# A change to a kernel

A Trainium2 kernel in raw Bass. Each change is traced through the code before it is run; then its result is given, and at the end why.

## The inputs

From the reference program:

~~~python
kernel_name = 'mk_recurrent_d2_jaxref_r8_d5fcc0'
~~~

The reference program's inputs, by name, type and shape:

~~~text
L0_attn_x: float32 [8, 256, 128]
L0_attn_W_in: float32 [256, 128]
L0_attn_W_conv: float32 [128, 1, 4]
L0_attn_b_conv: float32 [128]
L0_attn_W_xproj: float32 [32, 128]
L0_attn_W_dt: float32 [128, 128]
L0_attn_b_dt: float32 [128]
L0_attn_A_log: float32 [128, 16]
L0_attn_ln_gamma: float32 [128]
L0_attn_ln_beta: float32 [128]
L0_attn_W_out: float32 [128, 128]
L0_attn_b_out: float32 [128]
L0_ffn_Wr: float32 [128, 8]
L0_ffn_br: float32 [8]
L0_ffn_ln_g: float32 [128]
L0_ffn_ln_b: float32 [128]
L0_ffn_W1: float32 [8, 128, 512]
L0_ffn_b1: float32 [8, 512]
L0_ffn_W2: float32 [8, 512, 128]
L0_ffn_b2: float32 [8, 128]
L1_attn_in_proj_w: float32 [512, 128]
L1_attn_conv_w: float32 [256, 1, 4]
L1_attn_conv_b: float32 [256]
L1_attn_x_proj_w: float32 [192, 64]
L1_attn_dt_proj_w: float32 [256, 16]
L1_attn_dt_proj_b: float32 [256]
L1_attn_A_log: float32 [256, 16]
L1_attn_Dskip: float32 [256]
L1_attn_out_proj_w: float32 [128, 256]
L1_ffn_w_router: float32 [128, 8]
L1_ffn_w_gating: float32 [128, 8]
L1_ffn_w_gate: float32 [8, 128, 512]
L1_ffn_w_up: float32 [8, 128, 512]
L1_ffn_w_down: float32 [8, 512, 128]
~~~

## The kernel

This version passes the check below. Parts that the changes do not touch are left out, as marked.

~~~python
import concourse.bass as bass
from concourse import mybir
from contextlib import ExitStack
F32 = mybir.dt.float32
F32R = mybir.dt.float32r
ALU = mybir.AluOpType
ACT = mybir.ActivationFunctionType
AXX = mybir.AxisListType.X
B, L, D = 8, 256, 128
NB = 2
T = NB * L
PAIRS = B // NB
TT = T // 128
E, FT = 8, 4
UNITS = E * FT
N = 16
KC = 4
J1 = 2
C1 = J1 * N
Y_BANK, OUT_BANK, HID_BANK, DRIVE_BANK, UP_BANK, DX_BANK, HEAD_BANK = 0, 1, 2, 4, 5, 6, 7
# ... lines 21 to 23 left out
ROWS = 4
# ... lines 25 to 34 left out
NT = PAIRS * TT
BLOCK = 256
BLOCKS = (B * L - E) // BLOCK + E
PACK = dict(w1=FT * 128, w2=FT * D, b1=FT, b2=D)
PACK_COLS = sum(PACK.values())
ROUTE = dict(before=128, iota=NT * E, steps=E * E, blocks=BLOCKS * E, lane=1)
PE0 = {1: "xin", 9: "z", 13: "dt", 15: "row"}
# ... lines 42 to 50 stand in the diff
ACT1 = {5: "xn", 7: "xnT", 10: "lexp", 14: "row0", 17: "cwT", 19: "dt0", 22: "row1", 25: "dt1", 27: "ln", 29: "hand xr",
        30: "dec0"}
DVE1 = {1: "stat1", 2: "var1", 4: "xn", 9: "lmax", 11: "soft1", 12: "soft2", 13: "soft3", 21: "rest0", 26: "rest1",
# ... lines 54 to 59 stand in the diff
DECAYS1 = [[c for c in range(2, C1) if FT * e + 3 <= SCAN1[c] <= FT * e + 6] for e in range(E)]
PLACE = [k % SIX for k in range(UNITS - FT)] + [0, 1, 4, 5]
# ... lines 62 to 67 left out
DVE_TAIL_LAST = {27: "y", 29: "yn1 yn2", 31: "yn"}
PE_TAIL_LAST = {28: "y"}
# ... lines 70 to 87 stand in the diff
def cb_before(g):
    earlier = [n for n in range(min(g, PAIRS * N)) if CB_OF[n] == (CB_OF[g] if g < PAIRS * N else g - PAIRS * N)]
    return earlier[-1] if earlier else None
def cb_use(g):
    return CB_OF[:g + 1].count(CB_OF[g])
EARLY = dict(ident=128, vec0=V0_COLS, w_in0=2 * D, w_r0=E, w_dt0=D, w_row0=96, vec1=V1_COLS)
LATER = dict(w_out0=D, w_in1=2 * J1 * 128, w_r1=2 * E, w_row1=J1 * 96, w_out1=J1 * D)
SETUP_DVE = 16
def now(slots, u):
    if isinstance(slots, dict):
        return slots.get(u, "").split()
    return [c for c, at in enumerate(slots) if at == u]
def steps(slots):
    return " ".join(slots.values()).split()
# ... lines 102 to 104 left out
def pair_tail(own, last, s):
    i, u = divmod(s, UNITS)
# ... lines 107 to 113 stand in the diff
    return HID_BANK + STREAM.index(item) % HIDS
def stream_before(item, extras):
    items = [k for k in STREAM if extras or isinstance(k, int)]
    at, bank = STREAM.index(item), stream_bank(item)
    earlier = [k for k in items if stream_bank(k) == bank and STREAM.index(k) < at]
    return earlier[-1] if earlier else None
def up_bank(u):
    return Y_BANK if u >= LATE and u % 2 == 0 else UP_BANK
def up_before(u):
    earlier = [k for k in range(u) if up_bank(k) == up_bank(u)]
    return earlier[-1] if earlier else None
def freed(k, pair):
    earlier = [n for n in range(k) if PLACE[n] == PLACE[k]]
# ... lines 127 to 133 left out
        self.sem, self.per0, self.per1, self.start = sem, per0, per1, start
    def at0(self, i, n):
        return i * self.per0 + n + self.start
    def at1(self, i, n):
        return i * self.per1 + n + self.start + PAIRS * self.per0
class Chain:
    def __init__(self, eng, sem):
        self.eng, self.sem, self.n = eng, sem, 0
# ... lines 142 to 145 left out
def build(nc, x, out, x1, crow, cwrow, sorted_in, sorted_out, w):
    ctx = ExitStack()
    with ctx:
        sb = lambda name, shape, dt=F32: ctx.enter_context(nc.sbuf_tensor(name, shape, dt))
# ... lines 150 to 152 left out
        def sig(name, per0=1, per1=1, start=1):
            signals.append(Signal(ctx.enter_context(nc.semaphore(name)), per0, per1, start))
            return signals[-1]
        bank = [ctx.enter_context(nc.psum_tensor(f"bank{k}", [128, 512], F32)) for k in range(8)]
        brb, bout = sb("brb", [128, E]), sb("bout", [128, D])
        w_dt1 = sb("w_dt1", [64, J1 * 128])
# ... lines 159 to 163 left out
        ident, vec0, vec1, w_in0, w_r0, w_dt0, w_row0 = (part[n] for n in ("ident", "vec0", "vec1", "w_in0", "w_r0", "w_dt0", "w_row0"))
        later, part = parts("later", LATER)
        w_out0, w_in1, w_r1, w_row1 = (part[n] for n in ("w_out0", "w_in1", "w_r1", "w_row1"))
# ... lines 167 to 178 left out
        xt, xn = sb("xt", [128, TT, D]), sb("xn", [128, TT, D])
# ... lines 180 to 194 left out
        xs = sb("xs", [128, J1, T])
        sz = sb("sz", [128, J1, T])
        lg, lexp = sb("lg", [128, 2 * TT, E]), sb("lexp", [128, 2 * TT, E])
        lmax, lsum, linv = sb("lmax", [128, 2 * TT]), sb("lsum", [128, 2 * TT]), sb("linv", [128, 2 * TT])
        cw = sb("cw", [128, TT, E])
        cwT = sb("cwT", [E, T])
        sp_e, sp_u = sb("sp_e", [128, J1, T]), sb("sp_u", [128, J1, T])
        sp_x = sb("sp_x", [128, J1, T])
        sp_l = sp_u
        conv, th = sp_e[:, J1 - 1:, :], sp_x[:, J1 - 1, :]
        rows = sb("rows", [96, J1, T])
# ... lines 206 to 214 left out
        CB = sb("CB", [128, ROWS, 2, T])
# ... lines 216 to 239 left out
        xr, so = sb("xr", [128, TT, D]), sb("so", [128, TT, D])
# ... lines 241 to 260 left out
        blk_down, blk_out_ready = sig("blk_down", start=0), sig("blk_out_ready", start=0)
        wd_in = [sig(f"wd_in{e}", start=0) for e in range(E)]
        wu_in = sig("wu_in", start=0)
        cv_in, cv_step, cv_ready = sig("cv_in", start=0), sig("cv_step", start=0), sig("cv_ready", start=0)
        setup_act, setup_dve = sig("setup_act", start=0), sig("setup_dve", start=0)
        dve_step, pool_step, act_step = (ctx.enter_context(nc.semaphore(n)) for n in ("dve_step", "pool_step", "act_step"))
        x_in, r_in, x_out = sig("x_in", 0, 16, 0), sig("r_in", 16, 16, 0), sig("x_out", 16, 16, 0)
        rows_out = sig("rows_out", 32, 32 * J1)
        cb_in = [sig(f"cb_in{k}", 0, 32 * (C1 // ROWS), 0) for k in range(ROWS)]
        cb0_in = [sig(f"cb0_in{k}", start=0) for k in range(CB_RING)]
        cw_out = sig("cw_out", 0, 16)
        cw_in = [sig(f"cw_in{k}", 0, 16 * (E // CWR), 0) for k in range(CWR)]
        var_ready, rstd_ready = sig("var_ready", 0, 1), sig("rstd_ready", 0, 1)
        shift_ready = sig("shift_ready", 0, 1)
        xn_ready = sig("xn_ready")
        head_ps = sig("head_ps", len(BANK0), len(BANK1))
        head_read = sig("head_read", len(BANK0), len(BANK1))
# ... lines 278 to 280 left out
        sp_u_ready, sp_c_ready, sp_x_ready = (sig(n, 1, J1) for n in ("sp_u_ready", "sp_c_ready", "sp_x_ready"))
        sp_l_ready = sig("sp_l_ready")
        xh_ready, xl_ready, xr_ready = sig("xh_ready", 0, 1), sig("xl_ready", 0, 1), sig("xr_ready", 0, 1)
        delta_ready, dx_ready = sig("delta_ready", 1, J1), sig("dx_ready", 1, J1)
        kept_ready = sig("kept_ready", 0, 1)
        drive_ready, decay_ready = sig("drive_ready", N, C1), sig("decay_ready", N, C1)
# ... lines 287 to 290 left out
        yfT_ready, yf_ps, tg_ready, g_ready = sig("yfT_ready", 0, 1), sig("yf_ps", 0, 1), sig("tg_ready"), sig("g_ready", 1, 1, 2)
# ... lines 292 to 296 left out
        def x_tile(q):
            return x_cols[q]
# ... lines 299 to 309 left out
        def by_batch(ap):
            return ap.rearrange("p (b l) -> p b l", b=NB)
# ... lines 312 to 324 stand in the diff
            return ap.rearrange("p (k a) -> p k a", a=1).to_broadcast((128, ap.shape[1], E))
        def col0(name, k=0):
            return vec0[:, V0[name] + k:V0[name] + k + 1]
        def col1(name, k=0):
            return vec1[:, V1[name] + k:V1[name] + k + 1]
        @block.sync
        def _(sp):
# ... lines 332 to 342 left out
            def load_x(j):
                sp.wait_ge(xn_ready.sem, xn_ready.at1(j, 0))
                sp.wait_ge(x_out.sem, x_out.at0(j + 1, 0))
                sp.dma_start(xt[:, :, :], tokens(x1, j)).then_inc(x_in.sem, 16)
            def load_cb0(g):
                if g % N == 0:
                    sp.wait_ge(rows_out.sem, rows_out.at0(g // N, 32))
                if cb_before(g) is not None:
                    sp.wait_ge(state_used.sem, state_used.at0(0, cb_before(g) + 1))
# ... lines 352 to 357 stand in the diff
                    sp.wait_ge(state_used.sem, state_used.at1(j, c - ROWS + 1))
                m, n = c // N, c % N
                for h in range(2):
                    src = crow[j % 2, m, N * h + n:N * h + n + 1, :, :].rearrange("n k t -> n (k t)")
                    dst = CB[64 * h:64 * h + 64, c % ROWS, :, :].rearrange("p k t -> p (k t)")
                    sp.dma_start(dst, src.to_broadcast((64, 2 * T))).then_inc(cb_in[c % ROWS].sem, 16)
            def send_rows(j, layer, m):
                sp.wait_ge(*(use0(head_read, j, "row") if layer == 0 else use1(head_read, j, f"row{m}")))
# ... lines 366 to 373 stand in the diff
                        sp.wait_ge(scattered[k].sem, scattered[k].at0(0, 16 * PAIRS))
                if b >= 2:
                    sp.wait_ge(blk_turned.sem, blk_turned.at0(0, b - 1))
                src = sorted_in[BLOCK * b:BLOCK * b + BLOCK, :].rearrange("(k p) d -> p k d", p=128)
                sp.dma_start(blk_x[:, b % 2, :, :], src).then_inc(blk_in[b % 2].sem, 16)
            def store_block(b):
                sp.wait_ge(blk_out_ready.sem, blk_out_ready.at0(0, b + 1))
                dst = sorted_out[BLOCK * b:BLOCK * b + BLOCK, :].rearrange("(k p) d -> p k d", p=128)
                sp.dma_start(dst, blk_out[:, b % 2, :, :]).then_inc(blk_out_done[b % 2].sem, 16)
            def load_cw(j, e):
                if j == 0 and e == 0:
# ... lines 385 to 396 stand in the diff
                sp.dma_start(tokens(x1 if layer == 0 else out, i), so_tile(i) if layer == 0 else so[:, :, :]).then_inc(x_out.sem, 16)
            def load_residual(i, layer):
                at = out_ready.at0 if layer == 0 else out_ready.at1
                sp.wait_ge(out_ready.sem, at(i, 0))
                sp.dma_start(xr[:, :, :], tokens(x if layer == 0 else x1, i)).then_inc(r_in.sem, 16)
# ... lines 402 to 411 left out
            sp.dma_start(w_dt1[:, :], w["w_dt1"]).then_inc(late_in.sem, 16)
            sp.dma_start(later[:, :], w["later"]).then_inc(late_in.sem, 16)
            for k in range(KC):
                dst = w_cv[:, k, :] if k < KC - 1 else xw[:, 0, 0:J1 * 128]
                sp.dma_start(dst, w["conv1"][k:k + 1, :].to_broadcast((128, J1 * 128))).then_inc(cv_in.sem, 16)
# ... lines 417 to 419 left out
            for s in range(PAIRS * UNITS):
# ... lines 421 to 426 left out
                for b in now(STORE_AT, s):
# ... lines 428 to 434 stand in the diff
                        send_cw(0)
                    if step in ("row0", "row1"):
# ... lines 437 to 451 stand in the diff
                if s == DOWN_AT[-1] + 6:
                    sp.wait_ge(blk_down.sem, blk_down.at0(0, BLOCKS))
                for e in range(E):
                    if s == (DOWN_AT[-1] + 6 + e if e < 6 else 3 * UNITS + 2 + e):
                        if e == 6:
                            sp.wait_ge(yT_ready.sem, yT_ready.at0(3, 0))
# ... lines 458 to 471 stand in the diff
                        load_x(i + 2)
# ... lines 473 to 492 left out
        def _(dve):
# ... lines 494 to 599 left out
            def form_delta(at, k, m, tiles_, decayed):
                dve.wait_ge(sp_l_ready.sem, at(sp_l_ready, 1))
                dve.wait_ge(sp_x_ready.sem, at(sp_x_ready, tiles_))
                dve.wait_ge(decay_ready.sem, decayed)
                v.tensor_tensor(delta[:, k, :], sp_x[:, m, :], sp_l[:, m, :], ALU.add).then_inc(delta_ready.sem, 1)
# ... lines 605 to 654 left out
            def gated0(i):
                dve.wait_ge(g_ready.sem, g_ready.at0(i, 1))
                dve.wait_ge(s_read.sem, s_read.at0(i, 1))
                for k in range(TT):
                    here = so_tile(i)[:, k, :]
                    last = v.scalar_tensor_tensor(out=here, in0=tg[:, k, :], scalar=hp[:, TT * i + k:TT * i + k + 1], in1=here,
                                                  op0=ALU.mult, op1=ALU.mult)
                last.then_inc(gated.sem, 1)
            def slot0(s):
# ... lines 664 to 674 left out
                for k in now(GATE_AT, s):
# ... lines 676 to 682 stand in the diff
                    tail(i, name)
                if u == LATE - 1:
                    gated0(i)
            def head1(name, j):
                m = tile_of(name)
                if name == "stat1":
# ... lines 689 to 697 left out
                if name == "lmax":
# ... lines 699 to 701 left out
                    v.tensor_tensor(lg[:, :, :], lps, over_e(lmax[:, :]), ALU.subtract).then_inc(head_read.sem, 1)
# ... lines 703 to 707 left out
                if name == "soft2":
                    step(v.tensor_tensor(cw[:, :, :], lexp[:, 0:TT, :], lexp[:, TT:, :], ALU.mult))
                    step(v.tensor_reduce(lsum[:, 0:TT], cw[:, :, :], AXX, ALU.add))
                    step(v.tensor_scalar(lsum[:, 0:TT], lsum[:, 0:TT], 1e-9, None, ALU.add))
                if name == "soft3":
                    step(v.reciprocal(linv[:, 0:TT], lsum[:, 0:TT]))
                    v.tensor_tensor(cw[:, :, :], cw[:, :, :], over_e(linv[:, 0:TT]), ALU.mult).then_inc(choice_ready.sem, 1)
# ... lines 715 to 724 stand in the diff
            def finish_hidden(i, u):
# ... lines 726 to 728 left out
                v.tensor_tensor(hid[:, u % 2, :], sg[:, PLACE[u], :], bank[up_bank(u)][:, :], ALU.mult).then_inc(hid_ready.sem, 1)
            def finish_y(i, m):
# ... lines 731 to 733 left out
                if m == 1:
                    dve.wait_ge(yT_ready.sem, yT_ready.at1(i, 2))
                    dve.wait_ge(yz_ready.sem, yz_ready.at1(i, 1))
# ... lines 737 to 744 stand in the diff
                    if k > 0:
# ... lines 746 to 834 left out
        def _(pool):
# ... lines 836 to 918 left out
            def slot0(s):
                i, u = divmod(s, UNITS)
                for g in now(CH0, s - 1):
# ... lines 922 to 928 stand in the diff
                for b in now(PACK_AT, s):
                    load_pack(b)
                for k in now(GATHER_AT, s):
                    fetch(k)
                for k in now(GATED_AT, s - 1):
                    add_residual(so_tile(k), in0(k))
            def add_residual(tile, at):
                pool.wait_ge(gated.sem, at(gated, 1))
                pool.wait_ge(r_in.sem, at(r_in, 16))
                p.tensor_tensor(tile, tile, xr[:, :, :], ALU.add).then_inc(out_ready.sem, 1)
# ... lines 939 to 1003 left out
        def _(act):
            a = nc.scalar
            step = Chain(act, act_step)
            hb = bank[HEAD_BANK]
# ... lines 1008 to 1010 left out
            def shifted(dst, src, root_, shift_, ready, done):
                act.wait_ge(*ready)
                for k in range(TT):
                    last = a.activation(dst[:, k, :], src[:, k, :], ACT.Identity, bias=shift_[:, k:k + 1], scale=root_[:, k:k + 1])
                last.then_inc(done.sem, 1)
# ... lines 1016 to 1020 left out
            def copy_x(q):
                act.wait_ge(xnT_ps.sem, xnT_ps.at0(0, q + 1))
                a.activation(x_tile(q), bank[HID_BANK + q % 2][:, :], ACT.Copy).then_inc(xnT_read.sem, 1)
            def first_tap(m, col, at_pad, at_delta):
                act.wait_ge(*at_pad)
# ... lines 1026 to 1036 stand in the diff
            def head0(name, j):
                if name == "xin":
                    act.wait_ge(*use0(head_ps, j, "xin"))
                    a.activation(xpad[:, 0, :, KC - 1:], by_batch(hb[:, :]), ACT.Copy).then_inc(head_read.sem, 1)
                    first_tap(0, col0, use0(head_read, j, "xin"), delta_ready.at0(j, 0))
                if name == "th":
                    act.wait_ge(conv_ready.sem, conv_ready.at0(j, 1))
                    act.wait_ge(sp_l_ready.sem, sp_l_ready.at0(j, 0))
# ... lines 1045 to 1051 stand in the diff
                    a.activation(warm[:, :], ones[:, :], ACT.Exp)
                if name == "row":
                    act.wait_ge(*use0(head_ps, j, "row"))
                    act.wait_ge(rows_out.sem, rows_out.at0(j, 0))
                    a.activation(rows[:, 0, :], hb[0:96, :], ACT.Copy).then_inc(head_read.sem, 1)
            def head1(name, j):
                m = tile_of(name)
                if name == "xn":
                    act.wait_ge(x_in.sem, x_in.at1(j, 16))
                    act.wait_ge(head_ps.sem, head_ps.at1(j, 0))
                    act.wait_ge(shift_ready.sem, shift_ready.at1(j, 1))
                    for k in range(TT):
                        last = a.activation(xn[:, k, :], xt[:, k, :], ACT.Identity, bias=shift[:, k:k + 1], scale=rstd[:, k:k + 1])
                    last.then_inc(xn_ready.sem, 1)
                if name == "xnT":
                    act.wait_ge(*use1(head_ps, j, "xnT"))
                    act.wait_ge(xr_ready.sem, xr_ready.at1(j, 0))
                    act.wait_ge(xl_ready.sem, xl_ready.at1(j, 0))
                    a.activation(XNT, by_batch(hb[:, :]), ACT.Copy).then_inc(head_read.sem, 1)
                if name in ("xs0", "xs1"):
# ... lines 1072 to 1074 left out
                    a.activation(xs[:, m, :], extra_bank(j, f"xi{m}"), ACT.Silu, bias=col1("bconv", m)).then_inc(head_read.sem, 1)
                if name == "xr":
                    act.wait_ge(yT_ready.sem, yT_ready.at1(j, 0 if first_pair(j) else -1))
                    act.wait_ge(xw_ready.sem, xw_ready.at1(j, 0))
                    a.activation(by_batch(XR[:, :]), XNT, ACT.Copy).then_inc(xr_ready.sem, 1)
                if name == "lexp":
                    act.wait_ge(*use1(head_read, j, "logits"))
                    a.activation(lexp[:, 0:TT, :], lg[:, 0:TT, :], ACT.Exp)
                    a.activation(lexp[:, TT:, :], lg[:, TT:, :], ACT.Exp, scale=1.0 / GATE_TEMP).then_inc(lexp_ready.sem, 1)
                if name in ("sz0", "sz1"):
                    act.wait_ge(*use1(head_ps, j, f"z{m}"))
                    act.wait_ge(kept_ready.sem, kept_ready.at1(j, 0))
                    a.activation(sz[:, m, :], extra_bank(j, f"z{m}"), ACT.Silu).then_inc(head_read.sem, 1)
# ... lines 1088 to 1110 stand in the diff
                a.activation(by_batch(XH[:, :]), XNT, ACT.Copy).then_inc(xh_ready.sem, 1)
            def keep(i):
                act.wait_ge(*use1(head_read, i, "xi1"))
                act.wait_ge(s_ps.sem, s_ps.at1(i, 0))
                for m in range(J1):
                    a.activation(xd[:, m, :], xs[:, m, :], ACT.Identity, scale=col1("dskip", m))
                act.wait_ge(*use1(head_read, i, "z1"))
                act.wait_ge(yz_ready.sem, yz_ready.at1(i, 0))
                a.activation(szm[:, :, :], sz[:, :, :], ACT.Copy, scale=0.5).then_inc(kept_ready.sem, 1)
            def exponential(at, c, m, negA, free):
                act.wait_ge(delta_ready.sem, at(delta_ready, m + 1))
# ... lines 1122 to 1149 left out
            def tanh0(i):
# ... lines 1151 to 1153 left out
                for k in range(TT):
                    last = a.activation(tg[:, k, :], got[:, k, :], ACT.Tanh, scale=hp[:, TT * i + k:TT * i + k + 1])
                last.then_inc(tg_ready.sem, 1)
            def slot0(s):
# ... lines 1158 to 1160 left out
                        decay0(g + AHEAD)
                for b in now(TAKE_AT, s):
# ... lines 1163 to 1169 stand in the diff
                for k in now(TANH_AT, s):
                    tanh0(k)
                for e in now(SPLIT_AT, s):
                    split_high(e)
            def silu(i, u):
                act.wait_ge(hid_ps.sem, hid_ps.at1(i, u + 1))
                act.wait_ge(hid_ready.sem, hid_ready.at1(i, freed(u, i)))
# ... lines 1177 to 1185 stand in the diff
                    if e in EXTRA and i + 1 < PAIRS:
                        head1({"x": "xs", "z": "sz"}[EXTRA[e][0]] + EXTRA[e][-1], i + 1)
                    for f in range(FT):
                        silu(i, u + f)
                    if u > 0 and late:
# ... lines 1191 to 1207 left out
            first_late = lambda u: None
# ... lines 1209 to 1247 left out
        def _(pe):
            t = nc.tensor
            hb = bank[HEAD_BANK]
            def transposes(dst, src, done):
# ... lines 1252 to 1259 stand in the diff
                if q >= 2:
                    pe.wait_ge(xnT_read.sem, xnT_read.at0(0, q - 1))
                transposes(bank[HID_BANK + q % 2], lambda k: x_rows[:, q, k, :], xnT_ps)
            def logits(q):
                pe.wait_ge(xnT_read.sem, xnT_read.at0(0, q + 1))
                for k in range(TT):
                    at = E * (TT * q + k)
                    last = t.matmul(bank[OUT_BANK][:, at:at + E], x_tile(q)[:, 128 * k:128 * k + 128], w_r0[:, :], start=True, stop=True)
                last.then_inc(logits_ps.sem, 1)
            def rank():
                pe.wait_ge(onehot_ready.sem, onehot_ready.at0(0, 1))
                pe.wait_ge(route_in.sem, route_in.at0(0, 16))
                t.matmul(bank[UP_BANK][:, 0:NT * E], r_before, onehot, start=True, stop=True)
                t.matmul(bank[UP_BANK][:, NT * E:2 * NT * E], ones128[:, :], onehot, start=True, stop=True).then_inc(rank_ps.sem, 1)
            def head0(name, j):
# ... lines 1275 to 1287 stand in the diff
                    pe.wait_ge(xnT_read.sem, xnT_read.at0(0, PAIRS))
                if b >= 1:
                    pe.wait_ge(blk_relu.sem, blk_relu.at0(0, FT * (b - 1) + 2))
                for k in range(2):
                    last = t.transpose(bank[HID_BANK][:, 128 * k:128 * k + 128], blk_x[:, b % 2, k, :], ident[:, :])
                last.then_inc(blk_turned.sem, 1)
            def up_block(b):
                pe.wait_ge(blk_xT_ready.sem, blk_xT_ready.at0(0, b + 1))
                pe.wait_ge(pack_in[b % PACKS].sem, pack_in[b % PACKS].at0(0, 16 * (b // PACKS + 1)))
                for f in range(FT):
                    if b >= 1 and f % 2 == 0:
                        pe.wait_ge(blk_relu.sem, blk_relu.at0(0, FT * (b - 1) + f + 2))
                    dst = bank[HID_BANK + f // 2][:, BLOCK * (f % 2):BLOCK * (f % 2) + BLOCK]
                    t.matmul(dst, pack[:, b % PACKS, 128 * f:128 * f + 128], blk_xT[:, b % 2, :], start=True, stop=True).then_inc(blk_up.sem, 1)
            def down_block(b):
# ... lines 1303 to 1305 left out
                else:
                    pe.wait_ge(blk_out_ready.sem, blk_out_ready.at0(0, b))
                for k in range(2):
                    dst = bank[OUT_BANK][:, 128 * k:128 * k + 128]
                    for f in range(FT):
                        at = FT * 128 + D * f
                        t.matmul(dst, blk_h[:, b % 2, f, 128 * k:128 * k + 128], pack[:, b % PACKS, at:at + D], start=(f == 0), stop=False)
# ... lines 1313 to 1325 stand in the diff
            def project(j, name, taps):
                m = int(name[2])
                dst = extra_bank(j, name[:3])
# ... lines 1329 to 1333 left out
            def head1(name, j):
# ... lines 1335 to 1356 left out
                if name in ("z0", "z1"):
                    m = J1 + int(name[-1])
                    t.matmul(by_batch(extra_bank(j, name)), w_in1[:, 128 * m:128 * m + 128], XNT, start=True, stop=True).then_inc(head_ps.sem, 1)
                if name == "logits":
                    for k in range(2 * TT):
                        kind, tile = k // TT, k % TT
                        last = t.matmul(hb[:, E * k:E * k + E], xn_tile(tile),
                                        w_r1[:, E * kind:E * kind + E], start=True, stop=True)
                    last.then_inc(head_ps.sem, 1)
# ... lines 1366 to 1380 stand in the diff
                t.matmul(dst, wh[:, e, ws], XL[:, :], start=False, stop=False)
                return t.matmul(dst, wl[:, e, ws], XH[:, :], start=False, stop=stop)
            def sum_product(g):
# ... lines 1384 to 1387 left out
                t.matmul(bank[Y_BANK][:, :], ident[:, :], product[:, g % RING_Y, :], start=(c == 0), stop=(c == N - 1)).then_inc(summed.sem, 1)
            def gate1(i, u):
# ... lines 1390 to 1395 stand in the diff
                if before is None:
                    pe.wait_ge(silu_ready.sem, silu_ready.at1(i, u + 1 - HIDS))
                elif isinstance(before, int):
                    pe.wait_ge(silu_ready.sem, silu_ready.at1(i, before + 1))
                else:
                    pe.wait_ge(*use1(head_read, i + 1, before))
                three_passes(bank[stream_bank(u)][:, :], e, f, True).then_inc(hid_ps.sem, 1)
            def tail(i, name):
# ... lines 1404 to 1413 left out
                if name == "s":
                    pe.wait_ge(ynT_ready.sem, ynT_ready.at0(i, 1))
                    for k in range(TT):
                        last = t.matmul(tail_bank(i)[:, 128 * k:128 * k + 128], ynT[:, 128 * k:128 * k + 128], w_out0[:, :],
                                        start=True, stop=True)
                    last.then_inc(s_ps.sem, 1)
            def slot0(s):
# ... lines 1421 to 1430 stand in the diff
                    up_block(b)
                for b in now(DOWN_AT, s):
                    down_block(b)
            def transpose_mixture(at, last_read):
                pe.wait_ge(yfT_ready.sem, at(yfT_ready, 1))
                pe.wait_ge(head_read.sem, last_read)
# ... lines 1437 to 1440 left out
            def up1(i, u):
# ... lines 1442 to 1454 left out
                t.matmul(bank[up_bank(u)][:, :], wu[:, e, 128 * f:128 * f + 128], xw[:, e % 2, :], start=True, stop=True).then_inc(up_ps.sem, 1)
# ... lines 1456 to 1462 stand in the diff
                pe.wait_ge(hid_ready.sem, hid_ready.at1(i, u + 1))
                ins = t.matmul(bank[OUT_BANK][:, :], wd[:, u, :], hid[:, u % 2, :], start=(u == 0), stop=(u == UNITS - 1))
                ins.then_inc(down_done.sem, 1)
            def slot1(i, u, head=None, j=None, late=None):
# ... lines 1467 to 1475 stand in the diff
                if u % FT == FT - 1 and u + 1 < UNITS:
                    for k in range(1 if more and (u + 1) // FT in EXTRA else 2):
                        gate1(i, u + 1 + k)
                if u == UNITS - 1 and more:
                    gate1(i + 1, 0)
# ... lines 1481 to 1542 left out
def program(nc, x, out, w):
    x1 = nc.dram_tensor("x1", (B * L, D), F32, kind="Internal").ap()
    crow = nc.dram_tensor("crow", (2, J1, 2 * N, 2, T), F32, kind="Internal").ap()
    cwrow = nc.dram_tensor("cwrow", (2, E, T), F32, kind="Internal").ap()
    sorted_in = nc.dram_tensor("sorted_in", (BLOCKS * BLOCK, D), F32, kind="Internal").ap()
    sorted_out = nc.dram_tensor("sorted_out", (BLOCKS * BLOCK, D), F32, kind="Internal").ap()
# ... lines 1549 to 1600 left out
    for name, (shape, dt) in CONSTS.items():
# ... lines 1602 to 1608 left out
~~~

## The check

Each version is built for the chip and then run in the instruction-level simulator with its race detector on. The run must end, and the outputs must be finite and agree with the reference within bounds. A version can fail by a data race, a semaphore race, a deadlock, NaN or inf, wrong values, a read of memory that it has not written, or a refusal by the build. The simulator fills memory that was never written with NaN and refuses most reads of bytes that still belong to an earlier tile. The race detector takes semaphore waits and drains, with what follows from them, as order. Queue order serves between TensorE's matmuls and transposes, except in the row-tile case below; on another engine it does not order a compute instruction's write after an earlier compute instruction's read, whatever the distance. It also counts as data races, when nothing orders them, two engines on one PSUM bank and 32-partition quadrant, reads included; two matmuls from different row tiles of one tiling mode into one bank and quadrant; and two Pool instructions in which different Q7 cores both read or both write the same 16 partitions, the cores being counted from each operand's start partition. A wait on an engine's compute instruction covers its earlier compute instructions. Most reads of SBUF or PSUM bytes last written under another tensor's name are refused, padding included.

## Change 1, to the kernel above

~~~diff
--- before.py
+++ after.py
@@ -42,9 +42,13 @@
 ACT0 = {2: "xin", 8: "th", 14: "dt", 16: "row", 19: "ln"}
 DVE0 = {4: "tap1", 5: "tap2", 6: "tap3", 9: "xs", 11: "zx", 17: "rest", 21: "delta"}
 POOL0 = {18: "less"}
-HEAD1 = {6: "stat1", 7: "var1", 9: "xn", 11: "xnT", 12: "logits", 13: "lmax", 14: "lexp xi0 xs0",
-         16: "row0", 17: "soft1 xi1 xs1", 19: "soft2", 20: "soft3", 21: "cwT", 22: "dt0", 23: "z0 sz0 rest0",
-         24: "row1 less0", 25: "z1 sz1", 26: "dt1", 27: "rest1", 28: "less1", 29: "ln xr", 30: "del0", 31: "dec0"}
+PE10 = {4: "xnT", 7: "logits xi0", 8: "xi1", 9: "z0", 10: "z1", 13: "row0", 14: "row1", 16: "dt0", 17: "dt1", 18: "cwT"}
+ACT10 = {3: "xn", 5: "xnT", 9: "lexp", 11: "xs0 xs1 sz0 sz1", 14: "row0", 15: "row1", 17: "dt0", 18: "dt1", 19: "cwT", 20: "hand",
+         22: "ln", 28: "xr", 29: "dec0"}
+DVE10 = {0: "stat1", 1: "var1", 2: "xn", 8: "lmax", 11: "soft1", 12: "soft2", 13: "soft3", 19: "rest0", 20: "rest1",
+         22: "low", 25: "del0"}
+POOL10 = {1: "var1", 20: "less0", 21: "less1"}
+BANK_OF10 = dict(xnT=7, logits=7, xi0=2, xi1=3, z0=1, z1=7, row0=2, row1=3, dt0=1, dt1=7, cwT=2)
 EXTRA = {3: "xi0", 4: "xi1", 5: "z0", 6: "z1"}
 PE1 = {6: "xnT", 8: "logits", 9: "xi0a", 10: "xi0b", 13: "row0 xi1a", 14: "xi1b", 15: "cwT", 17: "dt0", 18: "z0",
        21: "row1", 22: "z1", 23: "dt1"}
@@ -54,6 +58,7 @@
         29: "del0", 30: "low"}
 POOL1 = {2: "var1", 21: "less0", 27: "less1"}
 XW_SLOT = 30
+FIRST_GATES = [125, 127]
 CH0 = [UNITS * i + (2 * c if i < PAIRS - 1 else int(1.5 * c)) for i in range(PAIRS) for c in range(N)]
 CHUNKS1 = [c if c < 8 else c - 1 for c in range(C1)]
 SCAN1 = [at + 1 for at in CHUNKS1]
@@ -70,18 +75,18 @@
 POOL_TAIL_LAST = {29: "yn2"}
 DVE_LATE0 = {1: "ynT", 3: "s"}
 PE_LATE0 = {0: "yn", 2: "s"}
-SCATTER_AT = list(range(NT))
-UP_AT = [22 + 4 * b for b in range(BLOCKS)]
+SCATTER_AT = [k // 4 for k in range(NT)]
+UP_AT = [12 + 4 * b for b in range(BLOCKS)]
 TURN_AT, TURN_IN_AT = [at - 2 for at in UP_AT], [at - 1 for at in UP_AT]
 RELU_AT, DOWN_AT, TAKE_AT = ([at + lag for at in UP_AT] for lag in (1, 3, 4))
 PACK_AT, LOAD_AT, STORE_AT = ([at + lag for at in UP_AT] for lag in (-6, -5, 6))
 PACKS = 3
 SPLIT_AT = [30 + 8 * e for e in range(E)]
 SPLIT_LOW_AT = [at + 3 for at in SPLIT_AT]
-GATHER_AT = [86, 91, 95, 112]
-TANH_AT = [91, 95, 99, 116]
-GATE_AT = [92, 96, 109, 118]
-GATED_AT = [92, 96, 109]
+GATHER_AT = [76, 84, 92, 112]
+TANH_AT = [81, 89, 98, 117]
+GATE_AT = [83, 91, 101, 119]
+GATED_AT = [84, 92, 109]
 AHEAD = 4
 CB_RING = 6
 CB_OF = [g % CB_RING if g < 9 * CB_RING else (0, 1, 2, 3, 5)[(g - 9 * CB_RING) % 5] for g in range(PAIRS * N)]
@@ -107,7 +112,10 @@
     found = [(i, name) for name in now(last, u)] if i == PAIRS - 1 else []
     return ([(i - 1, name) for name in now(own, u + UNITS)] if i > 0 else []) + found
 BANK0 = "xin z dt row".split()
-BANK1 = [s for s in steps(HEAD1) if s in "xnT xi0 xi1 logits z0 z1 cwT row0 dt0 row1 dt1".split()]
+BANK1 = "xnT logits xi0 row0 xi1 cwT dt0 z0 row1 z1 dt1".split()
+BANK10 = list(BANK_OF10)
+def bank_order(j):
+    return BANK10 if j == 0 else BANK1
 STREAM = [item for e in range(E) for item in ([EXTRA[e]] if e in EXTRA else []) + list(range(FT * e, FT * e + FT))]
 assert len(STREAM) % HIDS == 0
 def stream_bank(item):
@@ -312,13 +320,15 @@
         def use0(signal, j, step):
             return signal.sem, signal.at0(j, BANK0.index(step) + 1)
         def use1(signal, j, step):
-            return signal.sem, signal.at1(j, BANK1.index(step) + 1)
+            return signal.sem, signal.at1(j, bank_order(j).index(step) + 1)
         def in0(i):
             return lambda signal, n: signal.at0(i, n)
         def in1(i):
             return lambda signal, n: signal.at1(i, n)
         def extra_bank(j, name):
-            return bank[HEAD_BANK if first_pair(j) else stream_bank(name)][:, :]
+            return bank[BANK_OF10[name] if first_pair(j) else stream_bank(name)][:, :]
+        def head_bank(j, name):
+            return bank[BANK_OF10[name] if first_pair(j) else HEAD_BANK]
         def first_pair(j):
             return isinstance(j, int) and j == 0
         def over_e(ap):
@@ -352,6 +362,8 @@
                 src = crow[(g // N) % 2, 0, g % N:g % N + 1, :, :].rearrange("n k t -> n (k t)")
                 sp.dma_start(cb_pair(g).rearrange("p k t -> p (k t)"), src.to_broadcast((128, 2 * T))).then_inc(cb0_in[CB_OF[g]].sem, 16)
             def load_cb1(j, c):
+                if c % N == 0:
+                    sp.wait_ge(rows_out.sem, rows_out.at1(j, 32 * (c // N + 1)))
                 if j == 0 and c < ROWS:
                     sp.wait_ge(state_used.sem, state_used.at0(0, cb_before(PAIRS * N + c) + 1))
                 else:
@@ -366,8 +378,6 @@
                 count = N if layer == 0 else 2 * N
                 for k, at in enumerate((0, 64)):
                     sp.dma_start(crow[j % 2, m, 0:count, k, :], rows[at:at + count, m, :]).then_inc(rows_out.sem, 16)
-                if layer == 1:
-                    sp.wait_ge(rows_out.sem, rows_out.at1(j, 32 * (m + 1)))
             def load_block(b):
                 if b == 0:
                     for k in range(TT):
@@ -385,12 +395,13 @@
                     sp.wait_ge(state_used.sem, state_used.at0(0, max(g for g in range(PAIRS * N) if CB_OF[g] == ROWS) + 1))
                 if j > 0 or e >= CWR:
                     sp.wait_ge(xw_ready.sem, xw_ready.at1(j, e - CWR + 1))
+                if e == 0:
+                    sp.wait_ge(cw_out.sem, cw_out.at1(j, 16))
                 src = cwrow[j % 2, e:e + 1, :].to_broadcast((128, T))
                 sp.dma_start(cwb[:, e % CWR, :], src).then_inc(cw_in[e % CWR].sem, 16)
             def send_cw(j):
                 sp.wait_ge(*use1(head_read, j, "cwT"))
                 sp.dma_start(cwrow[j % 2, :, :], cwT[:, :]).then_inc(cw_out.sem, 16)
-                sp.wait_ge(cw_out.sem, cw_out.at1(j, 16))
             def send_out(i, layer):
                 at = out_ready.at0 if layer == 0 else out_ready.at1
                 sp.wait_ge(out_ready.sem, at(i, 1))
@@ -428,7 +439,7 @@
                     store_block(b)
                 for e in now(SPLIT_AT, s + 10):
                     load_gate(e)
-                for step in now(HEAD1 if i == PAIRS - 1 else ACT0, u):
+                for step in now(ACT10 if i == PAIRS - 1 else ACT0, u):
                     if step == "row":
                         send_rows(i + 1, 0, 0)
                     if step == "cwT":
@@ -437,15 +448,15 @@
                         send_rows(0, 1, int(step[3]))
                 if s == UP_AT[-1] + 2:
                     load_residual(0, 0)
-                for j in now(GATE_AT[:PAIRS - 1], s - 2):
+                for j in now(GATED_AT, s - 3):
                     send_out(j, 0)
                     load_residual(j + 1, 0)
-                if s == GATE_AT[0] + 4:
+                if s == GATED_AT[0] + 5:
                     load_x(0)
                 for e in range(2, E):
                     if s == UNITS + 16 + e:
                         load_wu(e)
-                if s == GATE_AT[1] + 6:
+                if s == GATED_AT[1] + 8:
                     sp.wait_ge(x_out.sem, x_out.at0(2, 0))
                     load_wu(0)
                     load_wu(1)
@@ -458,14 +469,13 @@
                         load_wd(e)
             for i in range(PAIRS):
                 last = i == PAIRS - 1
-                if i == 0:
-                    load_x(1)
-                    load_cw(0, 0)
-                else:
+                if i > 0:
                     load_cw(i, 1)
                 for c in range(ROWS):
                     load_cb1(i, c)
                 if i == 0:
+                    load_cw(0, 0)
+                    load_x(1)
                     load_cw(0, 1)
                 for u in range(UNITS):
                     if u == LATE + 1 and i + 2 < PAIRS:
@@ -676,7 +686,7 @@
                     gate0(k)
                 for k in now(GATED_AT, s):
                     gated0(k)
-                for name in now(HEAD1 if i == PAIRS - 1 else DVE0, u):
+                for name in now(DVE10 if i == PAIRS - 1 else DVE0, u):
                     (head1 if i == PAIRS - 1 else head0)(name, 0 if i == PAIRS - 1 else i + 1)
             def late0(i, u):
                 for name in now(DVE_LATE0, u):
@@ -715,10 +725,9 @@
                 if name in ("rest0", "rest1"):
                     rounding(m, sp_u_ready.at1(j, m + 1))
                 if name == "low":
-                    if not first_pair(j):
-                        low1(j)
+                    low1(j)
                 if name == "del0":
-                    form_delta(lambda signal, n: signal.at1(j, n), 0, 0, J1, decay_ready.at1(j, 0 if first_pair(j) else -N))
+                    form_delta(lambda signal, n: signal.at1(j, n), 0, 0, J1, decay_ready.at0(PAIRS - 1, 0) if first_pair(j) else decay_ready.at1(j, -N))
             def low1(i):
                 dve.wait_ge(xh_ready.sem, xh_ready.at1(i, 1))
                 v.tensor_tensor(by_batch(XL[:, :]), XNT, by_batch(XH[:, :].bitcast(F32)), ALU.subtract).then_inc(xl_ready.sem, 1)
@@ -737,8 +746,6 @@
                     v.tensor_tensor(yT[:, 1, :], yT[:, 1, :], szm[:, 1, :], ALU.mult).then_inc(yz_ready.sem, 1)
             def slot1(i, u, head=None, j=None, late=None):
                 at = in1(i)
-                if u == 0 and late is first_late:
-                    low1(i)
                 if late:
                     late(u)
                 for k, c in enumerate(now(CHUNKS1, u - 1)):
@@ -922,7 +929,7 @@
                     multiply0(g)
                 for k, name in pair_tail(POOL_TAIL, POOL_TAIL_LAST, s):
                     root(veps_t[:, :], rstd_t[:, :], tvar_ready.at0(k, 1), tvar_ready, trstd_ready)
-                for name in now(HEAD1 if i == PAIRS - 1 else POOL0, u):
+                for name in now(POOL10 if i == PAIRS - 1 else POOL0, u):
                     (head1 if i == PAIRS - 1 else head0)(name, 0 if i == PAIRS - 1 else i + 1)
                 for k in now(SCATTER_AT, s):
                     scatter(k)
@@ -1026,11 +1033,11 @@
                 act.wait_ge(delta_ready.sem, at_delta)
                 a.activation(by_batch(conv[:, m, :]), xpad[:, m, :, 0:L], ACT.Identity, bias=col("bconv", m),
                              scale=col("conv", KC * m)).then_inc(tap_ready.sem, 1)
-            def softplus(m, bdt, at_x, at_delta, at_l):
+            def softplus(src, m, bdt, at_x, at_delta, at_l):
                 act.wait_ge(sp_x_ready.sem, at_x)
                 act.wait_ge(delta_ready.sem, at_delta)
-                step(a.activation(sp_e[:, m, :], hb[:, :], ACT.Abs, bias=bdt))
-                a.activation(sp_x[:, m, :], hb[:, :], ACT.Relu, bias=bdt).then_inc(head_read.sem, 1)
+                step(a.activation(sp_e[:, m, :], src[:, :], ACT.Abs, bias=bdt))
+                a.activation(sp_x[:, m, :], src[:, :], ACT.Relu, bias=bdt).then_inc(head_read.sem, 1)
                 step(a.activation(sp_e[:, m, :], sp_e[:, m, :], ACT.Exp, scale=-1.0))
                 act.wait_ge(sp_l_ready.sem, at_l)
                 a.activation(sp_u[:, m, :], sp_e[:, m, :], ACT.Copy, bias=1.0).then_inc(sp_u_ready.sem, 1)
@@ -1045,7 +1052,7 @@
                     a.activation(th[:, :], conv[:, 0, :], ACT.Tanh).then_inc(th_ready.sem, 1)
                 if name == "dt":
                     act.wait_ge(*use0(head_ps, j, "dt"))
-                    softplus(0, col0("bdt"), sp_x_ready.at0(j, 0), delta_ready.at0(j, 0), sp_l_ready.at0(j, 0))
+                    softplus(hb, 0, col0("bdt"), sp_x_ready.at0(j, 0), delta_ready.at0(j, 0), sp_l_ready.at0(j, 0))
                 if name == "ln":
                     act.wait_ge(sp_c_ready.sem, sp_c_ready.at0(j, 1))
                     a.activation(sp_l[:, 0, :], sp_u[:, 0, :], ACT.Ln).then_inc(sp_l_ready.sem, 1)
@@ -1088,23 +1095,23 @@
                 if name == "cwT":
                     act.wait_ge(*use1(head_ps, j, "cwT"))
                     act.wait_ge(cw_out.sem, cw_out.at1(j, 0))
-                    a.activation(cwT[:, :], hb[0:E, :], ACT.Copy).then_inc(head_read.sem, 1)
+                    a.activation(cwT[:, :], head_bank(j, "cwT")[0:E, :], ACT.Copy).then_inc(head_read.sem, 1)
                 if name in ("row0", "row1"):
                     act.wait_ge(*use1(head_ps, j, name))
                     act.wait_ge(rows_out.sem, rows_out.at1(j, 0))
-                    a.activation(rows[:, m, :], hb[0:96, :], ACT.Copy).then_inc(head_read.sem, 1)
+                    a.activation(rows[:, m, :], head_bank(j, name)[0:96, :], ACT.Copy).then_inc(head_read.sem, 1)
                 if name == "ln":
                     act.wait_ge(sp_c_ready.sem, sp_c_ready.at1(j, J1))
                     a.activation(sp_l[:, :, :], sp_u[:, :, :], ACT.Ln).then_inc(sp_l_ready.sem, 1)
                     a.activation(warm[:, :], ones[:, :], ACT.Exp)
-                if name == "hand" and not first_pair(j):
+                if name == "hand":
                     hand_over1(j)
                 if name == "dec0":
                     for c in range(2):
                         form_decay(j, c)
                 if name in ("dt0", "dt1"):
                     act.wait_ge(*use1(head_ps, j, name))
-                    softplus(m, col1("bdt", m), sp_x_ready.at1(j, 0), delta_ready.at1(j, 0), sp_l_ready.at1(j, 0))
+                    softplus(head_bank(j, name), m, col1("bdt", m), sp_x_ready.at1(j, 0), delta_ready.at1(j, 0), sp_l_ready.at1(j, 0))
             def hand_over1(i):
                 act.wait_ge(*use1(head_read, i, "xnT"))
                 act.wait_ge(hid_ps.sem, hid_ps.at1(i, 0))
@@ -1163,7 +1170,7 @@
                     take_out(b)
                 for b in now(RELU_AT, s):
                     relu(b)
-                for name in now(HEAD1 if i == PAIRS - 1 else ACT0, u):
+                for name in now(ACT10 if i == PAIRS - 1 else ACT0, u):
                     (head1 if i == PAIRS - 1 else head0)(name, 0 if i == PAIRS - 1 else i + 1)
                 for b in now(TURN_IN_AT, s):
                     turn_in(b)
@@ -1177,9 +1184,6 @@
                 a.activation(sg[:, PLACE[u], :], bank[stream_bank(u)][:, :], ACT.Silu).then_inc(silu_ready.sem, 1)
             def slot1(i, u, head=None, j=None, late=None):
                 e = u // FT
-                if u == 0 and late is first_late:
-                    hand_over1(i)
-                    act.wait_ge(g_ready.sem, g_ready.at0(PAIRS, 0))
                 if u == 0 and late:
                     late(u)
                 if u % FT == 0:
@@ -1252,8 +1256,7 @@
                 for k in range(TT):
                     last = t.transpose(dst[:, 128 * k:128 * k + 128], src(k), ident[:, :])
                 last.then_inc(done.sem, 1)
-            def head_product(rows, weights, rhs):
-                dst = hb[0:rows, :] if len(rhs.shape) == 2 else by_batch(hb[0:rows, :])
+            def head_product(dst, weights, rhs):
                 t.matmul(dst, weights, rhs, start=True, stop=True).then_inc(head_ps.sem, 1)
             def turn(q):
                 pe.wait_ge(xn_ready.sem, xn_ready.at0(0, q + 1))
@@ -1275,13 +1278,13 @@
                 pe.wait_ge(head_read.sem, head_read.at0(j, BANK0.index(name)))
                 if name == "xin":
                     pe.wait_ge(xnT_read.sem, xnT_read.at0(0, j + 1))
-                    head_product(128, w_in0[:, 0:D], x_tile(j))
+                    head_product(hb[:, :], w_in0[:, 0:D], x_tile(j))
                 if name == "z":
-                    head_product(128, w_in0[:, D:2 * D], x_tile(j))
+                    head_product(hb[:, :], w_in0[:, D:2 * D], x_tile(j))
                 if name == "dt":
-                    head_product(128, w_dt0[:, :], xs[:, 1, :])
+                    head_product(hb[:, :], w_dt0[:, :], xs[:, 1, :])
                 if name == "row":
-                    head_product(96, w_row0[:, :], xs[:, 1, :])
+                    head_product(hb[0:96, :], w_row0[:, :], xs[:, 1, :])
             def turn_block(b):
                 pe.wait_ge(blk_in[b % 2].sem, blk_in[b % 2].at0(0, 16 * (b // 2 + 1)))
                 if b == 0:
@@ -1313,13 +1316,18 @@
                     last = t.matmul(dst, top_row[:, :], pack[:, b % PACKS, PACK_COLS - D:PACK_COLS], start=False, stop=True)
                 last.then_inc(blk_down.sem, 1)
             def head_free(j, name):
-                at = BANK1.index(name)
-                if not first_pair(j):
-                    at = max([BANK1.index(k) + 1 for k in BANK1[:at] if k not in EXTRA.values()], default=0)
-                pe.wait_ge(head_read.sem, head_read.at1(j, at))
+                order = bank_order(j)
+                earlier = order[:order.index(name)]
+                if first_pair(j):
+                    same = [k for k in earlier if BANK_OF10[k] == BANK_OF10[name]]
+                else:
+                    same = [k for k in earlier if k not in EXTRA.values()]
+                pe.wait_ge(head_read.sem, head_read.at1(j, order.index(same[-1]) + 1 if same else 0))
             def extra_free(j, name):
                 if first_pair(j):
                     head_free(j, name)
+                    if BANK_OF10[name] == OUT_BANK:
+                        pe.wait_ge(blk_out_ready.sem, blk_out_ready.at0(0, BLOCKS))
                     return
                 before = stream_before(name, True)
                 pe.wait_ge(silu_ready.sem, silu_ready.at1(j - 1, before + 1))
@@ -1366,15 +1374,15 @@
                 if name == "cwT":
                     pe.wait_ge(choice_ready.sem, choice_ready.at1(j, 1))
                     for k in range(TT):
-                        last = t.transpose(hb[0:E, 128 * k:128 * k + 128], cw[:, k, :], ident[:, :])
+                        last = t.transpose(head_bank(j, name)[0:E, 128 * k:128 * k + 128], cw[:, k, :], ident[:, :])
                     last.then_inc(head_ps.sem, 1)
                 m = int(name[-1]) if name[-1] in "01" else 0
                 if name in ("row0", "row1"):
                     pe.wait_ge(*use1(head_read, j, f"xi{m}"))
-                    head_product(96, w_row1[:, 96 * m:96 * m + 96], xs[:, m, :])
+                    head_product(head_bank(j, name)[0:96, :], w_row1[:, 96 * m:96 * m + 96], xs[:, m, :])
                 if name in ("dt0", "dt1"):
                     pe.wait_ge(*use1(head_read, j, f"row{m}"))
-                    head_product(128, w_dt1[32:64, 128 * m:128 * m + 128], rows[32:64, m, :])
+                    head_product(head_bank(j, name)[:, :], w_dt1[32:64, 128 * m:128 * m + 128], rows[32:64, m, :])
             def three_passes(dst, e, f, stop):
                 ws = slice(128 * f, 128 * f + 128)
                 t.matmul(dst, wh[:, e, ws], XH[:, :], start=True, stop=False)
@@ -1390,6 +1398,8 @@
                 e, f = u // FT, u % FT
                 if u == 0:
                     pe.wait_ge(xl_ready.sem, xl_ready.at1(i, 1))
+                    if first_pair(i):
+                        pe.wait_ge(*use1(head_read, 0, "cwT"))
                 if f == 0:
                     pe.wait_ge(wl_ready.sem, wl_ready.at0(0, e + 1))
                 before = stream_before(u, i + 1 < PAIRS)
@@ -1421,10 +1431,12 @@
                 i, u = divmod(s, UNITS)
                 for g in now(CH0, s - SUM_LAG0):
                     sum_product(g)
-                for name in now(HEAD1 if i == PAIRS - 1 else PE0, u):
+                for name in now(PE10 if i == PAIRS - 1 else PE0, u):
                     (head1 if i == PAIRS - 1 else head0)(name, 0 if i == PAIRS - 1 else i + 1)
                 for k, name in pair_tail(PE_TAIL, PE_TAIL_LAST, s):
                     tail(k, name)
+                if s in FIRST_GATES:
+                    gate1(0, FIRST_GATES.index(s))
                 for b in now(TURN_AT, s):
                     turn_block(b)
                 for b in now(UP_AT, s):
@@ -1456,7 +1468,7 @@
             def down1(i, u):
                 if u == 0:
                     if i == 0:
-                        pe.wait_ge(blk_out_ready.sem, blk_out_ready.at0(0, BLOCKS))
+                        pe.wait_ge(head_read.sem, head_read.at1(1, 0))
                     pe.wait_ge(yfT_ready.sem, yfT_ready.at1(i, 0))
                 if u % FT == 0:
                     pe.wait_ge(wd_in[u // FT].sem, wd_in[u // FT].at0(0, 16))
@@ -1467,9 +1479,6 @@
                 if u == 0 and late:
                     late(u)
                 more = i + 1 < PAIRS
-                if u == 0 and first_pair(i):
-                    gate1(i, 0)
-                    gate1(i, 1)
                 if u % FT == 0:
                     for k in range(1 if more and u // FT in EXTRA else 2, FT):
                         gate1(i, u + k)
~~~

### Trace

1. The hunks, in diff order.
   - The shared table `HEAD1` becomes per-engine `PE10`, `ACT10`, `DVE10`, `POOL10`, with `BANK_OF10` placing first-pair heads in banks 7, 2, 3, 1. `FIRST_GATES` is added.
   - The `SCATTER_AT`, `UP_AT`, `GATHER_AT`, `TANH_AT`, `GATE_AT` and `GATED_AT` slots move earlier or shift.
   - `BANK1` becomes a literal and `bank_order`/`head_bank` are added; `use1` and `extra_bank` follow.
   - `load_cb1` gains a `rows_out` wait; `send_rows` loses one.
   - `load_cw` gains a `cw_out` wait; `send_cw` loses one.
   - SP slot timings move, and `load_x(1)` and `load_cw(0, 0)` move after the first CB loads.
   - DVE `low` and `hand` run for pair 0 inside layer 0, and `del0` takes a weaker `decay_ready` value.
   - ACT `softplus` takes a source bank, and `hand_over1` plus a `g_ready` wait leave `slot1`.
   - PE `head_product`, `head_free`, `extra_free`, `gate1` and `down1` change their waits.

2. Do the head orders agree? The literal `BANK1` is xnT, logits, xi0, row0, xi1, cwT, dt0, z0, row1, z1, dt1, which is the order of the old table. `BANK10` also has 11 names. PE issues xnT(4), logits xi0(7), xi1, z0, z1, row0(13), row1, dt0(16), dt1, cwT(18). ACT reads xnT(5), xs0 xs1 sz0 sz1(11), row0, row1, dt0, dt1, cwT(19). The logits are read by DVE at 8, and ACT's `lexp` at 9 waits for that read. Increments of `head_ps` and `head_read` therefore come in one order.

3. Are the new first-pair banks free?
   - Bank 2 (xi0): `head_free` finds no earlier user and waits `head_read.at1(0, 0)` = 16 + 1 = 17, the last layer-0 head read, ACT slot 64 + 16 = 80. BLOCKS = 2040 // 256 + 8 = 15, so the last up is 12 + 56 = 68 and the last relu 69, earlier on ACT. The wait covers it.
   - Bank 3 is the same.
   - Bank 1 (z0): `extra_free` adds `blk_out_ready.at0(0, BLOCKS)`.
   - row0 follows xi0, cwT follows row0, and dt1 follows z1, each by `same[-1]`.
   - `tail_bank` is left out, so its overlap with these banks cannot be judged.

4. First gates: `gate1(0, 0)` at slot 125 writes bank 2. It waits for `xl_ready` (DVE low, slot 118) and `use1(head_read, 0, "cwT")`, the last of the 11 reads. Bank 3 at slot 127 follows under the same wait. `down1` waits `head_read.at1(1, 0)`, which covers dt0's read of bank 1. These accesses are ordered.

5. ACT no longer waits `g_ready.at0(PAIRS, 0)` = 6 before writing `sg`. Can a silu pass the gate of pair 3 at DVE slot 119? `xl_ready` comes from slot 118, too early. However `dec0` on ACT (slot 125) waits for `delta_ready`, incremented by DVE `del0` at 96 + 25 = 121, behind that gate. A wait on an engine's compute instruction covers its earlier compute instructions, so the order survives.

6. `del0` waits `decay_ready.at0(3, 0)` = 49 instead of 65. Pair 3's decays end near ACT slot 112 (`CH0` of g = 59 is 96 + 16). `form_delta` also waits `sp_l_ready` 1, from ACT `ln` at slot 118, behind those decays. The weaker number loses nothing.

7. `x_out`: sends go at 87, 95 and 112. `load_x(0)` at 89 waits for the first send before the second is issued, and slot 100 waits for two before 112. One send is outstanding at each wait.

8. `cw_out`: one DMA per pair. `load_cw(0, 0)` waits `at1(0, 16)`, and only that increment can fill it. `load_cw(0, 1)` follows on SP after that wait. No mix of transfers there.

9. `rows_out`: the removed lines in `send_rows` were `if layer == 1: sp.wait_ge(rows_out.sem, rows_out.at1(j, 32 * (m + 1)))`. Each call issues two DMAs, `.then_inc(rows_out.sem, 16)` for `at` 0 and 64. For pair 0, let R be `at1(0, 0)`.
   - SP at slot 96 + 14 = 110 issues `send_rows(0, 1, 0)`: increments toward R + 32.
   - SP at slot 111 issues `send_rows(0, 1, 1)`: increments toward R + 64.
   - Is anything forcing the first two to land before the second two are issued? The second call waits for `head_read` of row1. ACT's row1 waits only `rows_out.at1(j, 0)`, which is R. PE row1 waits for xi1. None needs R + 32. The last `load_cb0` wait on `rows_out` is for g = 48, before these sends.
   - After the layer-0 slots, `load_cb1(0, 0)` waits `rows_out.at1(j, 32 * (0 // 16 + 1))` = R + 32. Four DMAs, 64 increments in all, may be in flight. Any mix amounting to 32 meets the wait, for instance both m = 1 transfers, or partial increments of all four.

10. Does queue order rescue it? The Trainium skill's DMA page says completion is not FIFO per issuing engine, and warns that two DMAs in flight sharing one semaphore can let a wait pass before the earlier one has landed. So R + 32 does not establish that `crow[0, 0]` is written. `load_cb1` then reads it from DRAM, so the data read is unordered as well. The later wait at c = 16 (R + 64) is a full total and sound.

11. The later pairs have the same form: both row sends for pair i + 1 belong to pair i's head, and `load_cb1(i + 1, 0)` starts the next pair with the partial total. The kernel's rings `cb_in{k}` and `blk_in[b % 2]` use one semaphore per slot.

12. Weighing: head banks, first gates, `g_ready` and delta appear ordered on the printed lines. The `rows_out` wait at half the outstanding total does not depend on a rare schedule, since no line orders m = 0's completion before m = 1's issue. The ambiguous wait is met before the DRAM read that relies on it, so a semaphore race is the forecast, with a data race on `crow` as its consequence.

Verdict before the run: it fails with a semaphore race (chance of passing: 8 in 100).

### Result

The version failed with a semaphore race.

~~~text
SemaphoreRace: SP (I-328) waits for semaphore $175 rows_out >= 161, which can be met by SP (I-312) (incremented it to 145), SP (I-313) (incremented it to 161) and also by SP (I-317) (incremented it to 177), SP (I-318) (incremented it to 193): on hardware the wait may pass after either.
~~~

## Trying a fix

Steps 9 and 10 found it: R is 129, I-312 and I-313 are the m = 0 sends (145, 161), I-317 and I-318 the m = 1 sends (177, 193). The wait for 161 must become the full total, 193, before the first `crow` read in `load_cb1`.

~~~diff
--- before.py
+++ after.py
@@ -363,6 +363,6 @@
                 sp.dma_start(cb_pair(g).rearrange("p k t -> p (k t)"), src.to_broadcast((128, 2 * T))).then_inc(cb0_in[CB_OF[g]].sem, 16)
             def load_cb1(j, c):
-                if c % N == 0:
-                    sp.wait_ge(rows_out.sem, rows_out.at1(j, 32 * (c // N + 1)))
+                if c == 0:
+                    sp.wait_ge(rows_out.sem, rows_out.at1(j, 32 * J1))
                 if j == 0 and c < ROWS:
                     sp.wait_ge(state_used.sem, state_used.at0(0, cb_before(PAIRS * N + c) + 1))
~~~

For pair 0 all four increments are needed to reach 193, and the next pair's sends follow this wait on SP, so none can stand in. Loads from c = 16 on inherit the order. For later pairs both sends likely precede `load_cb1(i + 1, 0)`, as step 11 reads them; otherwise SP would deadlock. A second fault in the left-out tail banks remains possible, but the printed head waits look sound. Chance of passing: 80 in 100.

The patched version passed the check.

The run confirms that a wait for 193 closes the race, in the simulator and not on a chip. The patch cures the fault but adds more order than needed: the m = 0 loads now wait for the m = 1 sends too. One semaphore per tile would keep that overlap. That later pairs send both tiles before `load_cb1(i + 1, 0)` rests on left-out lines; the passing run found no deadlock there.

## Why change 1 failed

A wait for DMAs is safe only if each increment that it does not count is ordered after the wait or after the increments that it counts; the Trainium skill's DMA page says completions are not FIFO per issuing engine. Before the change, `send_rows` waited for each layer-1 tile before the next was sent, so no count mixed two tiles. On a chip, `load_cb1` could read `crow[0, 0]` before it lands (not run).

The trace in hindsight. Steps 9 and 10 decided the case. Two labels in step 1 are wrong, without effect on the forecast: `hand` is an ACT step (`ACT10`, `hand_over1`), and only `low` runs on DVE; `head_product` holds no wait, and only its destination argument changes.

The first result settles the question in step 9: nothing holds back the m = 1 sends until the m = 0 sends have landed. The runs do not single out step 11's later pairs, and the data race on `crow` in step 12 was not reported.

Step 7 leaves out `load_x(1)`, which waits for two sends after the third is issued. It is safe because the wait at slot 100 already put the first two before the third.

Step 3 left `tail_bank` open, and step 5 relies on `form_decay` reaching the printed `delta_ready` wait and on what shares memory with `sg`, all unprinted. The patched version passed with these parts in place, which shows no fault there but does not test them alone.

To carry over. When a wait for a DMA's completion is moved later, past further DMAs on the same semaphore, check that each increment which its value does not count is ordered after the wait or after the increments that it counts. Without that order, a partial total names no particular transfer.
